# Attention phase: per-head output transpose and store split into four column quarters, and the per-head weight load split into ten column slices

A Trainium2 kernel in raw Bass for eight cores, reviewed for correctness before it was run.

## The reference

~~~python
import numpy as np
import jax
import jax.numpy as jnp
def _softmax(x, axis=-1):
    return jax.nn.softmax(x, axis=axis)
def _gelu(x):
    return jax.nn.gelu(x, approximate=True)
def _silu(x):
    return jax.nn.silu(x)
def _sigmoid(x):
    return jax.nn.sigmoid(x)
def _layernorm(x, axis=-1, eps=1e-5):
    m = jnp.mean(x, axis=axis, keepdims=True)
    v = jnp.var(x, axis=axis, keepdims=True)
    return (x - m) / jnp.sqrt(v + eps)
def _scatter_add(tgt, idx, src, axis=0):
    return tgt.at[idx].add(src)
def _segment_sum(src, seg, n):
    return jax.ops.segment_sum(src, seg, n)
kernel_name = 'mk_recurrent_d1_jaxref_2048_70be0d'
def setup_inputs(seed: int = 0):
    np.random.seed(seed)
    _w = jnp.asarray
    def _L0_attn_setup():
        import jax, jax.numpy as jnp
        import numpy as np
        import math
        DIM = 2048
        NH = 16
        Q_RANK = 1536
        KV_RANK = 512
        D_NOPE = 128
        D_ROPE = 64
        D_V = 128
        EPS = 1e-06
        B, S = (2, 2048)
        THETA = 10000.0
        def _rms_norm(x, w):
            return x * jax.lax.rsqrt(jnp.mean(x * x, axis=-1, keepdims=True) + EPS) * w
        def _rope_cos_sin(seq_len, d):
            inv_freq = 1.0 / THETA ** (jnp.arange(0, d, 2, dtype=jnp.float32) / d)
            t = jnp.arange(seq_len, dtype=jnp.float32)
            freqs = jnp.outer(t, inv_freq)
            return (jnp.cos(freqs), jnp.sin(freqs))
        def _apply_rope(x, cos, sin):
            x1 = x[..., 0::2]
            x2 = x[..., 1::2]
            c = cos[None, :, None, :]
            s = sin[None, :, None, :]
            o1 = x1 * c - x2 * s
            o2 = x1 * s + x2 * c
            return jnp.stack([o1, o2], axis=-1).reshape(x.shape)
        if __name__ == '__main__':
            inp = setup_inputs()
            y = jax.jit(reference)(**inp)
            print(y.shape, y.dtype)
        key = jax.random.key(seed)
        ks = jax.random.split(key, 10)
        sd = 0.02
        return {'x': jax.random.normal(ks[0], (B, S, DIM), dtype=jnp.float32), 'wq_down': jax.random.normal(ks[1], (Q_RANK, DIM), dtype=jnp.float32) * sd, 'wq_up': jax.random.normal(ks[2], (NH * D_NOPE, Q_RANK), dtype=jnp.float32) * sd, 'wq_rope': jax.random.normal(ks[3], (NH * D_ROPE, Q_RANK), dtype=jnp.float32) * sd, 'q_norm_w': jnp.ones((Q_RANK,), dtype=jnp.float32), 'wkv_down': jax.random.normal(ks[4], (KV_RANK, DIM), dtype=jnp.float32) * sd, 'kv_norm_w': jnp.ones((KV_RANK,), dtype=jnp.float32), 'wkv_up': jax.random.normal(ks[5], (NH * (D_NOPE + D_V), KV_RANK), dtype=jnp.float32) * sd, 'wk_rope': jax.random.normal(ks[6], (D_ROPE, DIM), dtype=jnp.float32) * sd, 'wo': jax.random.normal(ks[7], (DIM, NH * D_V), dtype=jnp.float32) * sd}
    _L0_attn_in = _L0_attn_setup()
    def _L0_ffn_setup():
        import jax, jax.numpy as jnp
        import numpy as np
        HIDDEN = 2048
        INTER = 5632
        B, S = (2, 2048)
        def _ternary(key, shape):
            return jax.random.randint(key, shape, -1, 2).astype(jnp.float32)
        key = jax.random.key(seed)
        ks = jax.random.split(key, 7)
        x = jax.random.normal(ks[0], (B, S, HIDDEN), dtype=jnp.float32)
        gate_w = _ternary(ks[1], (INTER, HIDDEN))
        up_w = _ternary(ks[2], (INTER, HIDDEN))
        down_w = _ternary(ks[3], (HIDDEN, INTER))
        gate_s = jax.random.uniform(ks[4], (INTER,), minval=0.01, maxval=0.1, dtype=jnp.float32)
        up_s = jax.random.uniform(ks[5], (INTER,), minval=0.01, maxval=0.1, dtype=jnp.float32)
        down_s = jax.random.uniform(ks[6], (HIDDEN,), minval=0.01, maxval=0.1, dtype=jnp.float32)
        return {'x': x, 'gate_w': gate_w, 'up_w': up_w, 'down_w': down_w, 'gate_s': gate_s, 'up_s': up_s, 'down_s': down_s}
    _L0_ffn_in = _L0_ffn_setup()
    _d = {
        "L0_attn_x": _L0_attn_in["x"],
        "L0_attn_wq_down": _L0_attn_in["wq_down"],
        "L0_attn_wq_up": _L0_attn_in["wq_up"],
        "L0_attn_wq_rope": _L0_attn_in["wq_rope"],
        "L0_attn_q_norm_w": _L0_attn_in["q_norm_w"],
        "L0_attn_wkv_down": _L0_attn_in["wkv_down"],
        "L0_attn_kv_norm_w": _L0_attn_in["kv_norm_w"],
        "L0_attn_wkv_up": _L0_attn_in["wkv_up"],
        "L0_attn_wk_rope": _L0_attn_in["wk_rope"],
        "L0_attn_wo": _L0_attn_in["wo"],
        "L0_ffn_gate_w": _L0_ffn_in["gate_w"],
        "L0_ffn_up_w": _L0_ffn_in["up_w"],
        "L0_ffn_down_w": _L0_ffn_in["down_w"],
        "L0_ffn_gate_s": _L0_ffn_in["gate_s"],
        "L0_ffn_up_s": _L0_ffn_in["up_s"],
        "L0_ffn_down_s": _L0_ffn_in["down_s"],
    }
    _x0 = _d["L0_attn_x"]
    _d["L0_attn_x"] = jax.random.normal(jax.random.fold_in(jax.random.key(seed), 1), (4, 4096, 2048), dtype=_x0.dtype)
    del _x0
    return _d
def reference(L0_attn_x, L0_attn_wq_down, L0_attn_wq_up, L0_attn_wq_rope, L0_attn_q_norm_w, L0_attn_wkv_down, L0_attn_kv_norm_w, L0_attn_wkv_up, L0_attn_wk_rope, L0_attn_wo, L0_ffn_gate_w, L0_ffn_up_w, L0_ffn_down_w, L0_ffn_gate_s, L0_ffn_up_s, L0_ffn_down_s):
    def _L0_attn_ref(x, wq_down, wq_up, wq_rope, q_norm_w, wkv_down, kv_norm_w, wkv_up, wk_rope, wo):
        import jax, jax.numpy as jnp
        import numpy as np
        import math
        DIM = 2048
        NH = 16
        Q_RANK = 1536
        KV_RANK = 512
        D_NOPE = 128
        D_ROPE = 64
        D_V = 128
        EPS = 1e-06
        B, S = (2, 2048)
        THETA = 10000.0
        def _rms_norm(x, w):
            return x * jax.lax.rsqrt(jnp.mean(x * x, axis=-1, keepdims=True) + EPS) * w
        def _rope_cos_sin(seq_len, d):
            inv_freq = 1.0 / THETA ** (jnp.arange(0, d, 2, dtype=jnp.float32) / d)
            t = jnp.arange(seq_len, dtype=jnp.float32)
            freqs = jnp.outer(t, inv_freq)
            return (jnp.cos(freqs), jnp.sin(freqs))
        def _apply_rope(x, cos, sin):
            x1 = x[..., 0::2]
            x2 = x[..., 1::2]
            c = cos[None, :, None, :]
            s = sin[None, :, None, :]
            o1 = x1 * c - x2 * s
            o2 = x1 * s + x2 * c
            return jnp.stack([o1, o2], axis=-1).reshape(x.shape)
        if __name__ == '__main__':
            inp = setup_inputs()
            y = jax.jit(reference)(**inp)
            print(y.shape, y.dtype)
        bs, seq_len, _ = x.shape
        q_c = _rms_norm(x @ wq_down.T, q_norm_w)
        q_nope = (q_c @ wq_up.T).reshape(bs, seq_len, NH, D_NOPE)
        q_pe = (q_c @ wq_rope.T).reshape(bs, seq_len, NH, D_ROPE)
        kv_c = _rms_norm(x @ wkv_down.T, kv_norm_w)
        kv_up = (kv_c @ wkv_up.T).reshape(bs, seq_len, NH, D_NOPE + D_V)
        k_nope = kv_up[..., :D_NOPE]
        v = kv_up[..., D_NOPE:]
        k_rope_shared = (x @ wk_rope.T).reshape(bs, seq_len, 1, D_ROPE)
        cos, sin = _rope_cos_sin(seq_len, D_ROPE)
        q_pe = _apply_rope(q_pe, cos, sin)
        k_rope_shared = _apply_rope(k_rope_shared, cos, sin)
        k_rope = jnp.broadcast_to(k_rope_shared, (bs, seq_len, NH, D_ROPE))
        q = jnp.concatenate([q_nope, q_pe], axis=-1)
        k = jnp.concatenate([k_nope, k_rope], axis=-1)
        scale = 1.0 / math.sqrt(D_NOPE + D_ROPE)
        scores = jnp.einsum('bqhd,bkhd->bhqk', q, k) * scale
        causal = jnp.tril(jnp.ones((seq_len, seq_len), dtype=bool))
        scores = jnp.where(causal[None, None], scores, -jnp.inf)
        probs = jax.nn.softmax(scores.astype(jnp.float32), axis=-1).astype(q.dtype)
        out = jnp.einsum('bhqk,bkhd->bqhd', probs, v)
        out = out.reshape(bs, seq_len, NH * D_V)
        return out @ wo.T
    def _L0_ffn_ref(x, gate_w, up_w, down_w, gate_s, up_s, down_s):
        import jax, jax.numpy as jnp
        import numpy as np
        HIDDEN = 2048
        INTER = 5632
        B, S = (2, 2048)
        def _ternary(key, shape):
            return jax.random.randint(key, shape, -1, 2).astype(jnp.float32)
        b, s, h = x.shape
        xf = x.reshape(b * s, h)
        g = jnp.einsum('th,ih->ti', xf, gate_w) * gate_s
        u = jnp.einsum('th,ih->ti', xf, up_w) * up_s
        hdn = jax.nn.silu(g) * u
        out = jnp.einsum('ti,hi->th', hdn, down_w) * down_s
        return out.reshape(b, s, -1)
    x = L0_attn_x
    xn = _layernorm(x, axis=-1)
    s = _L0_attn_ref(xn, L0_attn_wq_down, L0_attn_wq_up, L0_attn_wq_rope, L0_attn_q_norm_w, L0_attn_wkv_down, L0_attn_kv_norm_w, L0_attn_wkv_up, L0_attn_wk_rope, L0_attn_wo)
    g = _silu(_L0_ffn_ref(xn, L0_ffn_gate_w, L0_ffn_up_w, L0_ffn_down_w, L0_ffn_gate_s, L0_ffn_up_s, L0_ffn_down_s))
    x = x + s * g
    return x
~~~

## The kernel before

This version passed the check below.

Parts that the change does not touch are left out, as marked.

~~~python
import math
import numpy as np
import ml_dtypes
from contextlib import ExitStack
import concourse.bass as bass
import concourse.mybir as mybir
from concourse.bass_utils import run_bass_kernel_spmd
F32 = mybir.dt.float32
BF16 = mybir.dt.bfloat16
AF = mybir.ActivationFunctionType
ALU = mybir.AluOpType
AX = mybir.AxisListType
BF = ml_dtypes.bfloat16
B_, S, D = 4, 4096, 2048
NH, DN, DR, DV = 16, 128, 64, 128
QR, KVR, INTER = 1536, 512, 5632
NDC = D // 128
NRQ = QR // 128
NRKV = KVR // 128
NIC = INTER // 128
SCALE = 1.0 / math.sqrt(DN + DR)
EPS_LN, EPS_RMS = 1e-5, 1e-6
NEG = -1.0e30
THETA = 10000.0
OWN = S // 2
NB = OWN // 128
VS = 132
def _own_rows(par):
    return np.concatenate([np.arange(128) + (2 * i + par) * 128 for i in range(NB)])
def _angles(positions):
    invf = THETA ** (-np.arange(0, DR, 2, dtype=np.float64) / DR)
    ang = np.asarray(positions, dtype=np.float64)[None, :] * invf[:, None]
    return np.cos(ang).astype(np.float32), np.sin(ang).astype(np.float32)
def _tiles(mat, rows, cols):
    r, c = mat.shape
    return np.ascontiguousarray(
        mat.reshape(r // rows, rows, c // cols, cols).transpose(2, 1, 0, 3)
        .reshape(c // cols * rows, r // rows * cols))
def _prep(inputs):
    a = lambda x: np.ascontiguousarray(np.asarray(x, dtype=np.float32))
# ... lines 41 to 47 left out
    w["wqr"] = _tiles(wqr[perm].T, 128, 256)
    kvu = a(inputs["L0_attn_wkv_up"]).reshape(NH, DN + DV, KVR)
    qu = a(inputs["L0_attn_wq_up"]).reshape(NH, DN, QR)
    ups = []
    for h in range(NH):
        ups.append(np.concatenate([_tiles(kvu[h, :DN].T, 128, 128), _tiles(kvu[h, DN:].T, 128, 128),
                                   _tiles(qu[h].T, 128, 128)], axis=1))
    w["wup"] = np.concatenate(ups, axis=0)
    w["woP"] = _tiles(a(inputs["L0_attn_wo"]).T, 128, 512)
    w["gateP"] = _tiles(a(inputs["L0_ffn_gate_w"]).T, 128, 128)
    w["upP"] = _tiles(a(inputs["L0_ffn_up_w"]).T, 128, 128)
    w["downP"] = _tiles(a(inputs["L0_ffn_down_w"]).T, 128, 512)
    w["qnw"] = a(a(inputs["L0_attn_q_norm_w"]).reshape(NRQ, 128).T)
    w["kvnw"] = a(a(inputs["L0_attn_kv_norm_w"]).reshape(NRKV, 128).T)
    w["gs"] = a(a(inputs["L0_ffn_gate_s"]).reshape(NIC, 128).T)
    w["us"] = a(a(inputs["L0_ffn_up_s"]).reshape(NIC, 128).T)
    w["ds"] = a(np.broadcast_to(a(inputs["L0_ffn_down_s"])[None, :], (128, D)))
    w["ident16"] = np.eye(128, dtype=BF)
    w["ident32"] = np.eye(128, dtype=np.float32)
    x = np.asarray(inputs["L0_attn_x"], dtype=np.float32)
    maps, metas = [], []
    for c in range(8):
        b, par = c // 2, c % 2
        own, oth = _own_rows(par), _own_rows(1 - par)
        rows = np.concatenate([own, oth])
        m = dict(w)
        m["xk"] = np.ascontiguousarray(x[b][rows])
        cos, sin = _angles(rows)
        m["csk"] = np.ascontiguousarray(np.concatenate([cos, cos, -sin, sin], axis=0))
        m["csq"] = np.ascontiguousarray(np.concatenate([np.tile(cos[:, :OWN], (4, 1)),
                                                        np.tile(sin[:, :OWN], (4, 1))], axis=0))
        q, k = np.arange(128)[:, None], np.arange(128)[None, :]
        tri = np.where(k <= q, 0.0, NEG)
        far = np.full((128, 128), 0.0 if par == 1 else NEG)
        m["mask"] = np.concatenate([tri, far], axis=1).astype(BF)
        maps.append(m)
        metas.append(own)
    return maps, metas
class KB:
    SEMS = (["ph", "p", "v", "a", "g", "qc", "wa0", "wa1", "wa2", "xb0", "xb1", "xb2", "xst0", "xst1", "cs0", "cs1",
             "kst", "qst0", "qst1", "qst2", "qst3", "wr0", "wr1", "wr2", "wr3", "csq",
             "kv0", "kv1", "kv2", "kv3", "kv4", "kv5", "kv6", "kv7", "wu0", "wu1", "qp0", "qp1",
             "ot0", "ot1", "ost0", "ost1", "dcast"]
            + [f"t{i}" for i in range(7)] + [f"xt{z}{t}" for z in range(4) for t in range(2)] + [f"wq{z}" for z in range(6)]
            + ["cc", "cx0", "cx1", "cot", "gw0", "gw1", "dw0", "dw1", "dw2", "wo", "x0", "x1", "out0", "out1"])
    SELF = -1
    COMPUTE = ("ph", "p", "v", "a", "g")
    LATE = ("dcast",)
    def __init__(self):
        self.dry = True
        self.n = {s: 0 for s in self.SEMS}
        self.ms = {}
        self.sh = {}
        self.lastwait = {}
    def inc(self, instr, sem, k=1):
        self.n[sem] += k
        if not self.dry:
            instr.then_inc(self.sh[sem], k)
    def mark(self, key, sem):
        if self.dry:
            self.ms[key] = self.n[sem]
    def due(self, eng, sem, val):
        if val is None or val <= 0:
            return None
        k = (id(eng), sem)
        if self.lastwait.get(k, -1) >= val:
            return None
        self.lastwait[k] = val
        return val
    def wait(self, eng, sem, key):
        if self.dry:
            return
        val = self.n[sem] if key == self.SELF else self.ms.get(key)
        val = self.due(eng, sem, val)
        if val is not None:
            eng.wait_ge(self.sh[sem], val)
    def go(self, eng, make, waits, sem, key=None, k=1):
        if self.dry:
            self.n[sem] += k
            if key is not None:
                self.ms[key] = self.n[sem]
            return
        left = []
        for ws, wk in waits:
            val = self.n[ws] if wk == self.SELF else self.ms.get(wk)
            val = self.due(eng, ws, val)
            if val is not None:
                left.append((ws, val))
        for ws, val in left[:-1]:
            eng.wait_ge(self.sh[ws], val)
# ... lines 138 to 144 left out
class DryEng:
    def __getattr__(self, name):
        return lambda *a, **k: _DryInstr()
def r3(ap2d, nchunks):
    return ap2d.rearrange("p (a f) -> p a f", a=nchunks)
LAG = 6
NX = 3
NP, NPT, NS = 5, 7, 3
BORDER = [15, 0, 14, 1, 13, 2, 12, 3, 11, 4, 10, 5, 9, 6, 8, 7]
def build():
    nc = bass.Bass("TRN2", target_bir_lowering=False)
    dt = lambda name, shape, dtype, kind: nc.dram_tensor(name, shape, dtype, kind=kind).ap()
# ... lines 157 to 164 left out
    wqr_d = dt("wqr", [4 * 128, NRQ * 256], F32, ein)
    wup_d = dt("wup", [NH * 128, 20 * 128], F32, ein)
    wo_d = dt("woP", [4 * 128, NH * 512], F32, ein)
    gate_d = dt("gateP", [NIC * 128, D], F32, ein)
    up_d = dt("upP", [NIC * 128, D], F32, ein)
# ... lines 170 to 180 left out
    qpscr = dt("qpscr", [8 * 128, OWN], BF16, "Internal")
    oscr = dt("oscr", [4 * 128, NH * 512], BF16, "Internal")
    d16 = dt("d16", [4 * 128, NIC * 512], BF16, "Internal")
    wo16 = dt("wo16", [4 * 128, NH * 512], BF16, "Internal")
    kb = KB()
    SELF = KB.SELF
    with ExitStack() as gctx:
        sbt = lambda n, sh, d: gctx.enter_context(nc.sbuf_tensor(n, sh, d))
# ... lines 189 to 191 left out
        mask = sbt("mask_s", [128, 256], BF16)
        scq = sbt("scq", [128, NB], F32)
        for s in KB.SEMS:
            kb.sh[s] = gctx.enter_context(nc.semaphore("sem_" + s))
        blk = gctx.enter_context(nc.Block())
        on = {"sync": blk.sync, "gpsimd": blk.gpsimd, "tensor": blk.tensor,
              "vector": blk.vector, "scalar": blk.scalar}
        own_sem = {"sync": None, "gpsimd": "g", "tensor": "p", "vector": "v", "scalar": "a"}
        phase_idx = [0]
        def run_phase(sections):
            def wrap(name, fn):
                def g(e):
                    if not kb.dry and phase_idx[0]:
                        e.wait_ge(kb.sh["ph"], 5 * phase_idx[0])
                    pre = dict(kb.n)
                    fn(e)
                    for s_ in KB.SEMS:
                        if s_ not in KB.COMPUTE and s_ not in KB.LATE and kb.n[s_] != pre[s_]:
                            kb.wait(e, s_, SELF)
                    if own_sem[name]:
# ... lines 212 to 226 left out
        sbr = lambda n, sh, d: rctx.enter_context(nc.sbuf_tensor(n, sh, d))
        qraw = sbr("qraw", [128, NRQ * OWN], BF16)
        kro = sbr("kro", [128, S], BF16)
        with ExitStack() as ctx:
            sb = lambda n, sh, d: ctx.enter_context(nc.sbuf_tensor(n, sh, d))
            ps = lambda n, sh, d: ctx.enter_context(nc.psum_tensor(n, sh, d))
# ... lines 233 to 256 left out
            CSEQ = [8, 9, 0, 10, 1, 11, 2, 12, 3, 13, 4, 14, 5, 15, 6, 7]
            NC = len(CSEQ)
            LNS = 2 * NC
            def sched():
# ... lines 261 to 264 left out
                pend = {}
                for n, c in enumerate(CSEQ):
                    jobs = ([("q", 0), ("q", 1), ("q", 2), ("kv", 0), ("kv", 1), ("kr", 0),
                             ("q", 3), ("q", 4), ("q", 5)] if c < 8 else [("kv", 0), ("kv", 1), ("kr", 0)])
# ... lines 269 to 288 left out
            EV = sched()
# ... lines 290 to 347 left out
            def a_gp(e):
                H = NDC * KVR // 2
# ... lines 350 to 354 left out
                H = NDC * 256
# ... lines 356 to 392 left out
            def a_tensor(e):
# ... lines 394 to 397 left out
                for ev_ in EV:
                    if ev_[0] == "job":
# ... lines 400 to 406 left out
                        if job[0] == "kv":
                            kb.wait(e, "v", f"a_ka_{n - 2}")
                        else:
                            pk = order_mm.get(bank_of[(n,) + job] - 3)
                            if pk:
                                kb.wait(e, "v", f"a_ev_{pk}")
                        bk = bank(n, job)
                        X = xt[n % 4]
                        for z in range(1 if job[0] == "kr" else 2):
                            for dc in range(NDC):
                                if job[0] == "kv":
                                    k0 = dc * KVR + (job[1] * 2 + z) * 128
                                    wt = wkvd[:, k0:k0 + 128]
                                elif job[0] == "kr":
                                    wt = wkr[:, dc * 128:(dc + 1) * 128]
                                else:
                                    k0 = job[1] * NDC * 256 + dc * 256 + z * 128
                                    wt = wqd[:, k0:k0 + 128]
# ... lines 425 to 429 left out
                    elif ev_[0] in ("kb", "qc"):
# ... lines 431 to 433 left out
                        if ev_[0] == "kb":
                            kb.wait(e, "g", f"a_kadd_{n}")
                            mm_ = e.matmul(ps_st[:, 0:256], ones[:], acck[1][:, 0:256], start=True, stop=True)
                        else:
                            kb.wait(e, "g", f"a_add_{n}_5")
                            for tt in range(2):
# ... lines 440 to 444 left out
                        kb.mark(f"a_{ev_[0]}_{n}", "p")
            def newton(e, n, tag, cols, out_ap, mul):
                u, w, r0, t2 = (c_[:] for c_ in cols)
                kb.go(e, lambda: e.tensor_tensor(t2, r0, r0, ALU.mult), [("a", f"a_r0_{tag}_{n}"), ("v", SELF)], "v")
                kb.go(e, lambda: e.tensor_tensor(t2, t2, u, ALU.mult), [("v", SELF)], "v")
                kb.go(e, lambda: e.tensor_scalar(t2, t2, -0.5 * mul, 1.5 * mul, ALU.mult, ALU.add), [("v", SELF)], "v")
                kb.go(e, lambda: e.tensor_tensor(out_ap, r0, t2, ALU.mult), [("v", SELF)], "v", f"a_rs_{tag}_{n}")
            def a_vec(e):
                kb.go(e, lambda: e.memset(ones[:], 1.0), [], "v", "a_ones")
                kb.go(e, lambda: e.memset(kro[64:128, :], 0.0), [], "v")
                for ev_ in EV:
                    if ev_[0] == "L1":
# ... lines 457 to 463 left out
                        kb.go(e, lambda: e.bn_aggr(mv[sl][:], st6[sl][:]), [("v", SELF)], "v")
                        kb.go(e, lambda: e.tensor_scalar(ln[sl][:, 0:1], mv[sl][:, 1:2], EPS_LN, None,
                                                         ALU.add, ALU.bypass), [("v", SELF)], "v")
                        kb.go(e, lambda: e.reciprocal(ln[sl][:, 1:2], ln[sl][:, 0:1]),
# ... lines 468 to 480 left out
                    elif ev_[0] == "job":
# ... lines 482 to 484 left out
                        if job[0] == "q":
                            kb.wait(e, "qc", "a_consts")
                            r = job[1]
                            dst = r3(qraw[:], NRQ)[:, 2 * r:2 * r + 2, c * 256:(c + 1) * 256]
                            wt = qnw[:, 2 * r:2 * r + 2].unsqueeze(2).broadcast_to([128, 2, 256])
                            kb.go(e, lambda: e.tensor_tensor(dst, r3(bk[:], 2), wt, ALU.mult),
                                  [("a", f"a_sq_{n}_q_{r}")], "v", f"a_ev_{(n,) + job}")
                        elif job[0] == "kr":
# ... lines 493 to 499 left out
                    elif ev_[0] in ("kb", "qc"):
                        n = ev_[1]
                        u, w, dim, N = ((nu, nr, KVR, 256) if ev_[0] == "kb" else (sqc[0], sqc[1], QR, 2))
                        kb.go(e, lambda: e.tensor_scalar(u[:], ps_st[:, 0:N], 1.0 / dim, EPS_RMS,
                                                         ALU.mult, ALU.add),
# ... lines 505 to 524 left out
            def a_scalar(e):
                for ev_ in EV:
# ... lines 527 to 538 left out
                                                      bias=ln[tt % NX][:, 5:6], scale=ln[tt % NX][:, 4:5]),
                              [("v", f"a_ln_{n}_{t}")], "a", f"a_xn_{n}_{t}")
                    elif ev_[0] == "job":
                        _, n, job = ev_
                        if job[0] == "kr":
                            continue
                        nm, r = job
                        bk = bank(n, job)
                        if nm == "kv":
                            dst = acck[r]
                            w_ = [("p", f"a_kb_{n - 1}")]
                        elif r == 0:
                            dst = accq
                            w_ = [("p", f"a_qc_{q_prev[n]}")]
                        else:
                            dst = sq[r % 2]
                            w_ = [("g", sq_prev[(n, r)])]
                        kb.go(e, lambda: e.activation(dst[:], bk[:], AF.Square),
                              w_ + [("p", f"a_mm_{n}_{job}")], "a", f"a_sq_{n}_{nm}_{r}")
                    elif ev_[0] in ("kb", "qc"):
                        n = ev_[1]
                        w, r0 = (nr, nr) if ev_[0] == "kb" else (sqc[1], sqc[2])
                        kb.go(e, lambda: e.activation(r0[:], w[:], AF.Sqrt),
                              [("v", f"a_w1_{ev_[0]}_{n}")], "a", f"a_r0_{ev_[0]}_{n}")
            run_phase([("sync", a_sync), ("gpsimd", a_gp), ("tensor", a_tensor),
                       ("vector", a_vec), ("scalar", a_scalar)])
        bctx = gctx.enter_context(ExitStack())
        sbb = lambda n, sh, d: bctx.enter_context(nc.sbuf_tensor(n, sh, d))
        kvcn = sbb("kvcn", [128, NRKV * S], BF16)
        wup = [sbb(f"wup{i}", [128, 20 * 128], BF16) for i in range(2)]
        def load_wup(e, h):
            kb.inc(e.dma_start(out=wup[h % 2][:], in_=wup_d[h * 128:(h + 1) * 128, :]), f"wu{h % 2}", 16)
            kb.mark(f"b_wu_{h}", f"wu{h % 2}")
        with ExitStack() as ctx:
            sb = lambda n, sh, d: ctx.enter_context(nc.sbuf_tensor(n, sh, d))
            ps = lambda n, sh, d: ctx.enter_context(nc.psum_tensor(n, sh, d))
            wqr = [sb(f"wqr{i}", [128, NRQ * 256], BF16) for i in range(4)]
            cq = sb("cq", [128, OWN], F32)
            sn = sb("sn", [128, OWN], F32)
            rp = [[sb(f"rp{i}_{j}", [128, 512], F32) for j in range(4)] for i in range(2)]
            qst = [[sb(f"qst{i}_{z}", [128, 512], BF16) for z in range(2)] for i in range(2)]
            ps_r = [ps(f"ps_r{i}", [128, 512], F32) for i in range(6)]
            def r_sync(e):
                kb.inc(e.dma_start(out=cq[:], in_=csq_d[0:128, :]), "csq", 16)
                kb.inc(e.dma_start(out=sn[:], in_=csq_d[128:256, :]), "csq", 16)
                kb.mark("r_cs", "csq")
                for c in range(8):
                    kb.inc(e.dma_start(out=r3(kvcn[:], NRKV)[:, :, c * 512:(c + 1) * 512],
                                       in_=r3(kvscr[c * 128:(c + 1) * 128, :], NRKV)), f"kv{c}", 16)
                    kb.mark(f"r_kv_{c}", f"kv{c}")
            def r_gp(e):
                for hg in range(4):
                    kb.inc(e.dma_start(out=wqr[hg][:], in_=wqr_d[hg * 128:(hg + 1) * 128, :]), f"wr{hg}", 16)
                    kb.mark(f"r_w_{hg}", f"wr{hg}")
                    if hg < 2:
                        load_wup(e, hg)
                for hg in range(4):
                    for c in range(4):
                        u = hg * 4 + c
                        kb.wait(e, f"qst{(u % 2) * 2}", f"r_st_{u - 2}_0")
                        kb.wait(e, f"qst{(u % 2) * 2 + 1}", f"r_st_{u - 2}_1")
                        R = rp[u % 2]
# ... lines 601 to 618 left out
            def r_vec(e):
                kb.wait(e, "csq", "r_cs")
                for hg in range(4):
                    for c in range(4):
                        u = hg * 4 + c
                        R = rp[u % 2]
                        cc, ss = cq[:, c * 512:(c + 1) * 512], sn[:, c * 512:(c + 1) * 512]
                        E, O = ps_r[(u % 3) * 2], ps_r[(u % 3) * 2 + 1]
# ... lines 627 to 644 left out
        with ExitStack() as ctx:
            sb = lambda n, sh, d: ctx.enter_context(nc.sbuf_tensor(n, sh, d))
            ps = lambda n, sh, d: ctx.enter_context(nc.psum_tensor(n, sh, d))
            kk = [sb(f"kk{i}", [128, S], BF16) for i in range(2)]
            vv = [sb(f"vv{i}", [128, 32 * VS], BF16) for i in range(2)]
            qn = [sb(f"qn{i}", [128, OWN], BF16) for i in range(2)]
            qp = [sb(f"qp{i}", [128, OWN], BF16) for i in range(2)]
            pp = [sb(f"pp{i}", [128, 1024], BF16) for i in range(NP)]
            pt = [sb(f"pt{i}", [128, 1024], BF16) for i in range(NPT)]
            ost = [sb(f"ost{i}", [128, OWN], BF16) for i in range(2)]
            ot = [sb(f"ot{i}", [128, OWN], BF16) for i in range(2)]
            oacc = [sb(f"oacc{i}", [128, VS], F32) for i in range(4)]
            nmx = [sb(f"nmx{i}", [128, 1], F32) for i in range(8)]
            bia = [sb(f"bia{i}", [128, 1], F32) for i in range(8)]
            fac = [sb(f"fac{i}", [128, 1], F32) for i in range(8)]
            linv = [sb(f"linv{i}", [128, 1], F32) for i in range(4)]
            ps_s = [ps(f"ps_s{i}", [128, 1024], F32) for i in range(NS)]
            ps_o = [ps(f"ps_o{i}", [128, 512], F32) for i in range(2)]
            UNITS = []
            for h in range(NH):
                for oi, i in enumerate(BORDER):
                    ns = i // 4 + 1
                    for s_ in range(ns):
                        UNITS.append((h, i, s_, ns, h * NB + oi))
            NU = len(UNITS)
            PER_H = NU // NH
            PIECES = []
            for c in range(2):
                PIECES += [("q", 2 * c), ("k", 2 * c), ("k", 2 * c + 4), ("v", 2 * c), ("v", 2 * c + 4)]
            NPC = len(PIECES)
            AT = {}
            for k in range(NPC):
                AT.setdefault(LAG + 2 + k * (PER_H - LAG - 2) // NPC, []).append(k)
            LASTU = {h: (h + 1) * PER_H - 1 for h in range(NH)}
            def width(i, s_, ns):
                return 512 if s_ < ns - 1 else 128 * (i % 4 + 1)
            def steps():
                ev = [("piece", 0, k) for k in range(NPC)]
                for n in range(NU + LAG + 1):
                    if n >= LAG + 1:
                        ev.append(("merge", n - LAG - 1))
                    if n < NU:
                        ev.append(("S", n))
                    if n >= LAG and n - LAG < NU:
                        ev.append(("PV", n - LAG))
                    if n < NU and UNITS[n][0] + 1 < NH:
                        ev += [("piece", UNITS[n][0] + 1, k) for k in AT.get(n % PER_H, [])]
                return ev
            EV = steps()
            ring, freed = {}, []
            for ev_ in EV:
                if ev_[0] in ("S", "piece"):
                    ring[ev_] = len(freed)
                    freed.append(f"b_exp_{ev_[1]}" if ev_[0] == "S" else f"b_ue_{ev_[1]}_{ev_[2]}")
            def buf(ev_):
                return ps_s[ring[ev_] % NS]
            def emptied(ev_):
                k = ring[ev_] - NS
                return freed[k] if k >= 0 else None
            def b_sync(e):
                ot_next = 0
                for n in range(NU + LAG + 5):
                    if n < NU:
                        h, i, s_, ns, _ = UNITS[n]
                        w2 = 2 * width(i, s_, ns)
                        kb.wait(e, "a", f"b_exp_{n}")
                        kb.wait(e, "p", f"b_pv_{n - NPT}")
                        s_t = f"t{n % NPT}"
                        kb.inc(e.dma_start_transpose(out=r3(pt[n % NPT][:, 0:w2], w2 // 128),
                                                     in_=pp[n % NP][:, 0:w2]), s_t, 16)
                        kb.mark(f"b_t_{n}", s_t)
                    if ot_next < NH and n >= LASTU[ot_next] + LAG + 4:
                        h = ot_next
                        kb.wait(e, "g", f"b_on_{h * NB + NB - 1}")
                        kb.wait(e, f"ost{h % 2}", f"b_ost_{h - 2}")
                        kb.inc(e.dma_start_transpose(out=r3(ot[h % 2][:], NB), in_=ost[h % 2][:]), f"ot{h % 2}", 16)
                        kb.mark(f"b_ot_{h}", f"ot{h % 2}")
                        ot_next += 1
            def b_gp(e):
                for i in range(2):
                    kb.go(e, lambda: e.memset(qp[i][64:128, :], 0.0), [("g", SELF)], "g")
                    kb.go(e, lambda: e.memset(r3(vv[i][:], 32)[:, :, 128:129], 1.0), [("g", SELF)], "g", "b_init")
                def load_qp(h):
                    for z in range(2):
                        row = ((h // 4) * 2 + z) * 128 + 32 * (h % 4)
                        kb.inc(e.dma_start(out=qp[h % 2][z * 32:(z + 1) * 32, :],
                                           in_=qpscr[row:row + 32, :]), f"qp{h % 2}", 16)
                    kb.mark(f"b_qp_{h}", f"qp{h % 2}")
                load_qp(0)
                load_qp(1)
                def store_o(h):
                    kb.wait(e, f"ot{h % 2}", f"b_ot_{h}")
                    dst = oscr.rearrange("(g p) (h f) -> p g h f", p=128, h=NH)
                    kb.inc(e.dma_start(out=dst[:, :, h, :], in_=r3(ot[h % 2][:], 4)), f"ost{h % 2}", 16)
                    kb.mark(f"b_ost_{h}", f"ost{h % 2}")
                for h in range(NH):
                    for oi, i in enumerate(BORDER):
                        row = h * NB + oi
                        if oi == 0:
                            kb.wait(e, f"ot{h % 2}", f"b_ot_{h - 2}")
                        kb.go(e, lambda: e.tensor_scalar(ost[h % 2][:, i * 128:(i + 1) * 128],
                                                         oacc[row % 4][:, 0:128], linv[row % 4][:], None,
                                                         ALU.mult, ALU.bypass),
                              [("g", SELF), ("v", f"b_li_{row}")], "g", f"b_on_{row}")
                        if oi == 1 and h + 2 < NH:
                            kb.wait(e, "p", f"b_pc_{h}_{NPC - 1}")
                            load_wup(e, h + 2)
                        if oi == 2 and 1 <= h and h + 1 < NH:
                            kb.wait(e, "p", f"b_s_{LASTU[h - 1]}")
                            load_qp(h + 1)
                        if oi == 6 and h >= 1:
                            store_o(h - 1)
                store_o(NH - 1)
            def b_tensor(e):
                for c in range(8):
                    kb.wait(e, f"kv{c}", f"r_kv_{c}")
                for ev_ in EV:
                    if ev_[0] == "piece":
                        _, h, k = ev_
                        kind, c0 = PIECES[k]
                        kb.wait(e, f"wu{h % 2}", f"b_wu_{h}")
                        kb.wait(e, "a", emptied(ev_))
                        W = wup[h % 2]
                        for z in range(2):
                            c = c0 + z
                            bk = buf(ev_)[:, z * 512:(z + 1) * 512]
                            if kind == "q":
                                for r in range(NRQ):
                                    mm_ = e.matmul(bk, W[:, (8 + r) * 128:(9 + r) * 128],
                                                   qraw[:, r * OWN + c * 512:r * OWN + (c + 1) * 512],
                                                   start=(r == 0), stop=(r == NRQ - 1))
                            elif kind == "k":
                                for r in range(NRKV):
                                    mm_ = e.matmul(bk, W[:, r * 128:(r + 1) * 128],
                                                   kvcn[:, r * S + c * 512:r * S + (c + 1) * 512],
                                                   start=(r == 0), stop=(r == NRKV - 1))
                            else:
                                for u in range(4):
                                    for r in range(NRKV):
                                        k0 = r * S + (c * 4 + u) * 128
                                        mm_ = e.matmul(bk[:, u * 128:(u + 1) * 128], kvcn[:, k0:k0 + 128],
                                                       W[:, (4 + r) * 128:(5 + r) * 128],
                                                       start=(r == 0), stop=(r == NRKV - 1))
                        kb.inc(mm_, "p")
                        kb.mark(f"b_pc_{h}_{k}", "p")
                    elif ev_[0] == "S":
                        n = ev_[1]
                        h, i, s_, ns, _ = UNITS[n]
                        w = width(i, s_, ns)
                        if n % PER_H == 0:
                            kb.wait(e, "a", f"b_ue_{h}_{NPC - 1}")
# ... lines 796 to 798 left out
                        P = r3(buf(ev_)[:], 2)
                        diag = s_ == ns - 1
                        qs = slice(i * 128, (i + 1) * 128)
                        ks = [slice(z * OWN + s_ * 512, z * OWN + s_ * 512 + w) for z in range(2)]
                        for z in range(2):
                            e.matmul(P[:, z, 0:w], qn[h % 2][:, qs], kk[h % 2][:, ks[z]],
# ... lines 805 to 814 left out
                    elif ev_[0] == "PV":
                        n = ev_[1]
                        h, i, s_, ns, _ = UNITS[n]
                        w = width(i, s_, ns)
                        kb.wait(e, f"t{n % NPT}", f"b_t_{n}")
                        kb.wait(e, "v", f"b_mg_{n - 2}")
                        nt = w // 128
                        V = r3(vv[h % 2][:], 32)
                        for j in range(2 * nt):
                            kt = (j // nt) * NB + s_ * 4 + j % nt
                            mm_ = e.matmul(ps_o[n % 2][:, 0:129], pt[n % NPT][:, j * 128:(j + 1) * 128],
                                           V[:, kt, 0:129], start=(j == 0), stop=(j == 2 * nt - 1))
                        kb.inc(mm_, "p")
                        kb.mark(f"b_pv_{n}", "p")
            def b_vec(e):
                for ev_ in EV:
                    if ev_[0] == "S":
                        n = ev_[1]
                        h, i, s_, ns, _ = UNITS[n]
                        w = width(i, s_, ns)
                        kb.wait(e, "a", f"b_exp_{n - 7}")
                        kb.go(e, lambda: e.tensor_reduce(nmx[n % 8][:], r3(buf(ev_)[:], 2)[:, :, 0:w],
                                                         AX.XY, ALU.max, negate=True),
                              [("p", f"b_s_{n}")], "v")
                        if s_ == 0:
                            kb.go(e, lambda: e.tensor_scalar(bia[n % 8][:], nmx[n % 8][:], scq[:, i:i + 1],
                                                             None, ALU.mult, ALU.bypass),
                                  [("v", SELF)], "v", f"b_bia_{n}")
                        else:
                            kb.go(e, lambda: e.tensor_scalar(bia[n % 8][:], nmx[n % 8][:], scq[:, i:i + 1],
                                                             bia[(n - 1) % 8][:], ALU.mult, ALU.min),
                                  [("v", SELF)], "v", f"b_bia_{n}")
                    elif ev_[0] == "merge":
                        n = ev_[1]
                        h, i, s_, ns, row = UNITS[n]
                        A = oacc[row % 4]
                        O = ps_o[n % 2]
                        if s_ == 0:
                            kb.wait(e, "g", f"b_on_{row - 4}")
                            kb.go(e, lambda: e.tensor_copy(A[:, 0:129], O[:, 0:129]),
                                  [("p", f"b_pv_{n}")], "v", f"b_mg_{n}")
                        else:
                            kb.go(e, lambda: e.scalar_tensor_tensor(A[:, 0:129], A[:, 0:129], fac[n % 8][:],
                                                                    O[:, 0:129], ALU.mult, ALU.add),
                                  [("p", f"b_pv_{n}"), ("a", f"b_fac_{n}"), ("v", SELF)], "v", f"b_mg_{n}")
                        if s_ == ns - 1:
                            kb.go(e, lambda: e.reciprocal(linv[row % 4][:], A[:, 128:129]),
                                  [("v", SELF)], "v", f"b_li_{row}")
            def b_scalar(e):
                for ev_ in EV:
                    if ev_[0] == "S":
                        n = ev_[1]
                        h, i, s_, ns, _ = UNITS[n]
                        w = width(i, s_, ns)
                        if n >= NP:
                            kb.wait(e, f"t{(n - NP) % NPT}", f"b_t_{n - NP}")
                        kb.go(e, lambda: e.activation(r3(pp[n % NP][:, 0:2 * w], 2),
                                                      r3(buf(ev_)[:], 2)[:, :, 0:w], AF.Exp,
                                                      bias=bia[n % 8][:], scale=scq[:, i:i + 1]),
                              [("v", f"b_bia_{n}")], "a", f"b_exp_{n}")
# ... lines 875 to 879 left out
                    elif ev_[0] == "piece":
                        _, h, k = ev_
                        kind, c = PIECES[k]
                        if k == 0 and h >= 2:
                            kb.wait(e, "p", f"b_pv_{LASTU[h - 2]}")
                        if kind == "q":
                            dst, src = qn[h % 2][:, c * 512:(c + 2) * 512], buf(ev_)[:]
                        elif kind == "k":
                            dst, src = kk[h % 2][:, c * 512:(c + 2) * 512], buf(ev_)[:]
                        else:
                            dst, src = r3(vv[h % 2][:], 32)[:, c * 4:(c + 2) * 4, 0:128], r3(buf(ev_)[:], 8)
                        kb.go(e, lambda: e.activation(dst, src, AF.Copy), [("p", f"b_pc_{h}_{k}")], "a",
                              f"b_ue_{h}_{k}")
            run_phase([("sync", b_sync), ("gpsimd", b_gp), ("tensor", b_tensor),
# ... lines 894 to 896 left out
        with ExitStack() as ctx:
            sb = lambda n, sh, d: ctx.enter_context(nc.sbuf_tensor(n, sh, d))
            ps = lambda n, sh, d: ctx.enter_context(nc.psum_tensor(n, sh, d))
            hdn = sb("hdn", [128, NIC * 1024], BF16)
            xc = [sb(f"xc{i}", [128, NDC * 512], BF16) for i in range(2)]
            oc = sb("oc", [128, NH * 512], BF16)
            gw = [sb(f"gw{i}", [128, D], BF16) for i in range(2)]
            uw = [sb(f"uw{i}", [128, D], BF16) for i in range(2)]
            dw = [sb(f"dw{i}", [128, 4 * 512], BF16) for i in range(3)]
            wo = sb("wo_s", [128, NH * 512], BF16)
            gs = sb("gs_s", [128, NIC], F32)
            us = sb("us_s", [128, NIC], F32)
# ... lines 909 to 913 left out
            NGU = NIC * 2
            def c_sync(e):
# ... lines 916 to 921 left out
                q = 0
                kb.wait(e, "dcast", "c_cast")
                for g in range(4):
                    kb.wait(e, "p", f"c_wo_{g - 1}_3")
                    kb.inc(e.dma_start(out=oc[:], in_=oscr[g * 128:(g + 1) * 128, :]), "cot", 16)
                    kb.mark(f"c_o_{g}", "cot")
                    if g == 1:
# ... lines 929 to 933 left out
                    for db in range(4):
                        for pc in range(11):
# ... lines 936 to 941 left out
                            if pc == 2:
                                kb.wait(e, "p", f"c_wo_{g}_{db - 1}" if db else f"c_wo_{g - 1}_3")
                                kb.inc(e.dma_start(out=wo[:], in_=wo16[db * 128:(db + 1) * 128, :]), "wo", 16)
                                kb.mark(f"c_wol_{g}_{db}", "wo")
# ... lines 946 to 1106 left out
_BUILD_CACHE = {}
# ... lines 1108 to 1118 left out
~~~

## The change

The change breaks up two large per-head transfers of the attention phase so that they no longer hold up the small per-unit transposes. The attention output of a head is transposed and stored in four 512-column quarters, each as soon as its four query blocks are normalised. Each quarter gets its own `ot` and `ost` semaphore. The next weights in `wup` arrive as ten 256-column slices issued over rows 1 to 10 of a head.

~~~diff
--- before.py
+++ after.py
@@ -86,9 +86,9 @@
 class KB:
     SEMS = (["ph", "p", "v", "a", "g", "qc", "wa0", "wa1", "wa2", "xb0", "xb1", "xb2", "xst0", "xst1", "cs0", "cs1",
              "kst", "qst0", "qst1", "qst2", "qst3", "wr0", "wr1", "wr2", "wr3", "csq",
              "kv0", "kv1", "kv2", "kv3", "kv4", "kv5", "kv6", "kv7", "wu0", "wu1", "qp0", "qp1",
-             "ot0", "ot1", "ost0", "ost1", "dcast"]
+             "ot0", "ot1", "ot2", "ot3", "ost0", "ost1", "ost2", "ost3", "dcast"]
             + [f"t{i}" for i in range(7)] + [f"xt{z}{t}" for z in range(4) for t in range(2)] + [f"wq{z}" for z in range(6)]
             + ["cc", "cx0", "cx1", "cot", "gw0", "gw1", "dw0", "dw1", "dw2", "wo", "x0", "x1", "out0", "out1"])
     SELF = -1
     COMPUTE = ("ph", "p", "v", "a", "g")
@@ -565,10 +565,11 @@
         bctx = gctx.enter_context(ExitStack())
         sbb = lambda n, sh, d: bctx.enter_context(nc.sbuf_tensor(n, sh, d))
         kvcn = sbb("kvcn", [128, NRKV * S], BF16)
         wup = [sbb(f"wup{i}", [128, 20 * 128], BF16) for i in range(2)]
-        def load_wup(e, h):
-            kb.inc(e.dma_start(out=wup[h % 2][:], in_=wup_d[h * 128:(h + 1) * 128, :]), f"wu{h % 2}", 16)
+        def load_wup(e, h, part=None):
+            cols = slice(0, 2560) if part is None else slice(part * 256, (part + 1) * 256)
+            kb.inc(e.dma_start(out=wup[h % 2][:, cols], in_=wup_d[h * 128:(h + 1) * 128, cols]), f"wu{h % 2}", 16)
             kb.mark(f"b_wu_{h}", f"wu{h % 2}")
         with ExitStack() as ctx:
             sb = lambda n, sh, d: ctx.enter_context(nc.sbuf_tensor(n, sh, d))
             ps = lambda n, sh, d: ctx.enter_context(nc.psum_tensor(n, sh, d))
@@ -675,8 +676,12 @@
             AT = {}
             for k in range(NPC):
                 AT.setdefault(LAG + 2 + k * (PER_H - LAG - 2) // NPC, []).append(k)
             LASTU = {h: (h + 1) * PER_H - 1 for h in range(NH)}
+            LASTROW = {}
+            for n, (h, i, s_, ns, row) in enumerate(UNITS):
+                LASTROW[h, row - h * NB] = n
+            QUARTERS = {3: (7, 4), 0: (7, 7), 2: (15, 4), 1: (15, 7)}
             def width(i, s_, ns):
                 return 512 if s_ < ns - 1 else 128 * (i % 4 + 1)
             def steps():
                 ev = [("piece", 0, k) for k in range(NPC)]
@@ -701,10 +706,13 @@
             def emptied(ev_):
                 k = ring[ev_] - NS
                 return freed[k] if k >= 0 else None
             def b_sync(e):
-                ot_next = 0
-                for n in range(NU + LAG + 5):
+                turn = {}
+                for h in range(NH):
+                    for q, (oi, late) in QUARTERS.items():
+                        turn.setdefault(LASTROW[h, oi] + LAG + late, []).append((h, q))
+                for n in range(NU + LAG + 8):
                     if n < NU:
                         h, i, s_, ns, _ = UNITS[n]
                         w2 = 2 * width(i, s_, ns)
                         kb.wait(e, "a", f"b_exp_{n}")
@@ -712,15 +720,14 @@
                         s_t = f"t{n % NPT}"
                         kb.inc(e.dma_start_transpose(out=r3(pt[n % NPT][:, 0:w2], w2 // 128),
                                                      in_=pp[n % NP][:, 0:w2]), s_t, 16)
                         kb.mark(f"b_t_{n}", s_t)
-                    if ot_next < NH and n >= LASTU[ot_next] + LAG + 4:
-                        h = ot_next
-                        kb.wait(e, "g", f"b_on_{h * NB + NB - 1}")
-                        kb.wait(e, f"ost{h % 2}", f"b_ost_{h - 2}")
-                        kb.inc(e.dma_start_transpose(out=r3(ot[h % 2][:], NB), in_=ost[h % 2][:]), f"ot{h % 2}", 16)
-                        kb.mark(f"b_ot_{h}", f"ot{h % 2}")
-                        ot_next += 1
+                    for h, q in turn.get(n, []):
+                        kb.wait(e, "g", f"b_on_{h * NB + QUARTERS[q][0]}")
+                        kb.wait(e, f"ost{q}", f"b_ost_{h - 2}_{q}")
+                        cols = slice(q * 512, (q + 1) * 512)
+                        kb.inc(e.dma_start_transpose(out=r3(ot[h % 2][:, cols], 4), in_=ost[h % 2][:, cols]), f"ot{q}", 16)
+                        kb.mark(f"b_ot_{h}_{q}", f"ot{q}")
             def b_gp(e):
                 for i in range(2):
                     kb.go(e, lambda: e.memset(qp[i][64:128, :], 0.0), [("g", SELF)], "g")
                     kb.go(e, lambda: e.memset(r3(vv[i][:], 32)[:, :, 128:129], 1.0), [("g", SELF)], "g", "b_init")
@@ -731,31 +738,35 @@
                                            in_=qpscr[row:row + 32, :]), f"qp{h % 2}", 16)
                     kb.mark(f"b_qp_{h}", f"qp{h % 2}")
                 load_qp(0)
                 load_qp(1)
-                def store_o(h):
-                    kb.wait(e, f"ot{h % 2}", f"b_ot_{h}")
-                    dst = oscr.rearrange("(g p) (h f) -> p g h f", p=128, h=NH)
-                    kb.inc(e.dma_start(out=dst[:, :, h, :], in_=r3(ot[h % 2][:], 4)), f"ost{h % 2}", 16)
-                    kb.mark(f"b_ost_{h}", f"ost{h % 2}")
+                def store_o(h, quarters):
+                    for q in quarters:
+                        kb.wait(e, f"ot{q}", f"b_ot_{h}_{q}")
+                        kb.inc(e.dma_start(out=oscr[q * 128:(q + 1) * 128, h * 512:(h + 1) * 512],
+                                           in_=ot[h % 2][:, q * 512:(q + 1) * 512]), f"ost{q}", 16)
+                        kb.mark(f"b_ost_{h}_{q}", f"ost{q}")
                 for h in range(NH):
                     for oi, i in enumerate(BORDER):
                         row = h * NB + oi
                         if oi == 0:
-                            kb.wait(e, f"ot{h % 2}", f"b_ot_{h - 2}")
+                            for q in range(4):
+                                kb.wait(e, f"ot{q}", f"b_ot_{h - 2}_{q}")
                         kb.go(e, lambda: e.tensor_scalar(ost[h % 2][:, i * 128:(i + 1) * 128],
                                                          oacc[row % 4][:, 0:128], linv[row % 4][:], None,
                                                          ALU.mult, ALU.bypass),
                               [("g", SELF), ("v", f"b_li_{row}")], "g", f"b_on_{row}")
-                        if oi == 1 and h + 2 < NH:
+                        if 1 <= oi <= 10 and h + 2 < NH:
                             kb.wait(e, "p", f"b_pc_{h}_{NPC - 1}")
-                            load_wup(e, h + 2)
+                            load_wup(e, h + 2, oi - 1)
                         if oi == 2 and 1 <= h and h + 1 < NH:
                             kb.wait(e, "p", f"b_s_{LASTU[h - 1]}")
                             load_qp(h + 1)
                         if oi == 6 and h >= 1:
-                            store_o(h - 1)
-                store_o(NH - 1)
+                            store_o(h - 1, (2, 1))
+                        if oi == 14:
+                            store_o(h, (3, 0))
+                store_o(NH - 1, (2, 1))
             def b_tensor(e):
                 for c in range(8):
                     kb.wait(e, f"kv{c}", f"r_kv_{c}")
                 for ev_ in EV:
~~~

## The check

The check is the build for the chip, then a run in the instruction-level simulator with its race detector on. The run must end, and the outputs must be finite and agree with the reference within bounds. The ways it can end:

A. it passes
B. a data race: two accesses to the same memory (SBUF, PSUM or DRAM) that nothing orders, a PSUM bank conflict among them
C. a semaphore race: a wait that different increments can meet, or an increment or clear that is not ordered with a wait and can change what the wait sees
D. deadlock or hang: instructions wait on each other for ever, whether the build finds the cycle, the simulator stops, or the run times out
E. NaN or inf turns up in an output or on the way
F. wrong values: finite, but they differ from the reference by more than the check allows
G. a read of memory that was never written or still holds another tile's data, or an access out of bounds
H. the build refuses the kernel: no space, an operand or instruction that the hardware rules do not allow, or a check of the builder such as low-precision accumulation
I. the chip stops the program with an error

## The review, before the run

**Quarter readiness.** With `BORDER`, quarter 3 (i=12..15) is written at oi 0, 2, 4, 6 and quarter 0 at oi 1, 3, 5, 7. Quarter 2 is written at oi 8, 10, 12, 14 and quarter 1 at oi 9, 11, 13, 15. The waits on `b_on` of row 7 and row 15 cover them. Safe.

**Layout.** The old store put `ot[p, g*512+f]` at `oscr[g*128+p, h*512+f]`. The new slices `oscr[q*128:(q+1)*128, h*512:(h+1)*512]` do the same. The transpose of 512 columns into `r3(..., 4)` keeps the chunk order. Safe.

**Loop bounds.** `LASTROW` is 19 for oi 7 and 39 for oi 15, so the turns fall at offsets 29, 32, 49 and 52 from a head's first unit. The last turn is 639+6+7=652, inside `range(NU + LAG + 8)`, which ends at 653. Safe.

**Deadlock.** At offset 29 sync waits for row 7, which needs PV 19, issued at tensor step 25. GpSimd's `store_o(h - 1, (2, 1))` before row 7 needs sync offsets 9 and 12 of the same head. `store_o(h, (3, 0))` at oi 14 needs offsets 29 and 32, and these ask only for row 7. No cycle.

**`wup` slices.** 10 × 256 = 2560 columns. A reload adds 160 to `wu{h%2}`, and the last mark is the total, so the tensor waits for all ten. The first slice waits for `b_pc_{h}_{NPC-1}`, after the tensor passed its wait for `b_wu_h`. Slice 9 follows row 10 (unit 27), well before the pieces of head h+2 start at offset 8 of head h+1. Several DMAs under one total is safe.

**`ost` tiles and `ot` semaphores.** Transpose (h+1, q) needs `b_on` of row 7 or 15 of head h+1. GpSimd issues that row after its waits on `b_ot_{h}_{q}`: oi 14 of head h for q=3,0, and oi 6 of head h+1 for q=2,1. So the next increment of `ot{q}` always follows the wait on the previous one. GpSimd also rewrites `ost[h%2]` only after those waits. Safe.

**`ost` semaphores.** These deserve the least trust. The old names were `ost{h%2}`: store h came after transpose h, which came after the wait on store h-2, the previous increment of that semaphore. Only one store per semaphore could be outstanding.

Now `ost{q}` counts every head, while the staging tile is still `ot[h % 2]`. Store h brings `ost{q}` to 16(h+1). Sync waits with `kb.wait(e, f"ost{q}", f"b_ost_{h - 2}_{q}")`, a value of 16(h-1), meant to prove that stores 0..h-2 landed.

Store h-1 is issued after transpose (h-1, q), whose own wait covers only store h-3. GpSimd never waits on `ost{q}` inside the phase. So no wait on `ost{q}` orders the completion of store h-2 before the issue of store h-1, nor the increments of store h-1 after the wait.

Take h=2, q=3. Store (0,3) is issued at oi 14 of head 0 and store (1,3) at oi 14 of head 1. Sync waits for `ost3 >= 16` at offset 29 of head 2, when both may have counted. If store 0 were still in flight when store 1 counts, ten increments from store 0 and six from store 1 would meet 16 while part of `ot[0]` is still being read, and the transpose would then overwrite it.

The Trainium skill's DMA page says that completion is not FIFO per issuing engine and that two in-flight DMAs sharing a semaphore can satisfy a wait early. It asks for one semaphore per in-flight slot. Here the slots are (h%2, q), eight of them, on four semaphores.

In simulated time the stores lie about 40 units apart, so values should come out right. A happens-before detector should object. If it treats one queue's DMAs as completing in order, the version passes. Of the other slot semaphores visible in the file, `t` and `qst` keep the one-outstanding discipline, and `qp` and `wu` count several DMAs but only one reload at a time, waited for by its total.

**Numerics, space, uninitialised reads.** Arithmetic and tiles are unchanged. The list grows to 82 semaphores. The phase end waits on all `ost` totals before `oscr` is read.

A 0.28, B 0.06, C 0.60, D 0.02, E 0.00, F 0.01, G 0.01, H 0.02, I 0.00

Forecast: C

## The result

The version failed with a semaphore race.

~~~text
SemaphoreRace: SP (I-7149) waits for semaphore $144 sem_ost2 >= 224, which can be met by Pool (I-7943) (incremented it to 224) and also by Pool (I-7983) (incremented it to 240): on hardware the wait may pass after either.
~~~

## The repair

A later version passed the same check. Against the failing version:

~~~diff
--- before.py
+++ after.py
@@ -81,20 +81,20 @@
         far = np.full((128, 128), 0.0 if par == 1 else NEG)
         m["mask"] = np.concatenate([tri, far], axis=1).astype(BF)
         maps.append(m)
         metas.append(own)
     return maps, metas
 class KB:
     SEMS = (["ph", "p", "v", "a", "g", "qc", "wa0", "wa1", "wa2", "xb0", "xb1", "xb2", "xst0", "xst1", "cs0", "cs1",
              "kst", "qst0", "qst1", "qst2", "qst3", "wr0", "wr1", "wr2", "wr3", "csq",
              "kv0", "kv1", "kv2", "kv3", "kv4", "kv5", "kv6", "kv7", "wu0", "wu1", "qp0", "qp1",
-             "ot0", "ot1", "ot2", "ot3", "ost0", "ost1", "ost2", "ost3", "dcast"]
-            + [f"t{i}" for i in range(7)] + [f"xt{z}{t}" for z in range(4) for t in range(2)] + [f"wq{z}" for z in range(6)]
+             "dcast"]
+            + [f"t{i}" for i in range(7)] + [f"{k}{z}{q}" for k in ("ot", "ost") for z in range(2) for q in range(4)] + [f"xt{z}{t}" for z in range(4) for t in range(2)] + [f"wq{z}" for z in range(6)]
             + ["cc", "cx0", "cx1", "cot", "gw0", "gw1", "dw0", "dw1", "dw2", "wo", "x0", "x1", "out0", "out1"])
     SELF = -1
     COMPUTE = ("ph", "p", "v", "a", "g")
     LATE = ("dcast",)
     def __init__(self):
         self.dry = True
         self.n = {s: 0 for s in self.SEMS}
         self.ms = {}
         self.sh = {}
@@ -717,46 +717,46 @@
                         w2 = 2 * width(i, s_, ns)
                         kb.wait(e, "a", f"b_exp_{n}")
                         kb.wait(e, "p", f"b_pv_{n - NPT}")
                         s_t = f"t{n % NPT}"
                         kb.inc(e.dma_start_transpose(out=r3(pt[n % NPT][:, 0:w2], w2 // 128),
                                                      in_=pp[n % NP][:, 0:w2]), s_t, 16)
                         kb.mark(f"b_t_{n}", s_t)
                     for h, q in turn.get(n, []):
                         kb.wait(e, "g", f"b_on_{h * NB + QUARTERS[q][0]}")
-                        kb.wait(e, f"ost{q}", f"b_ost_{h - 2}_{q}")
+                        kb.wait(e, f"ost{h % 2}{q}", f"b_ost_{h - 2}_{q}")
                         cols = slice(q * 512, (q + 1) * 512)
-                        kb.inc(e.dma_start_transpose(out=r3(ot[h % 2][:, cols], 4), in_=ost[h % 2][:, cols]), f"ot{q}", 16)
-                        kb.mark(f"b_ot_{h}_{q}", f"ot{q}")
+                        kb.inc(e.dma_start_transpose(out=r3(ot[h % 2][:, cols], 4), in_=ost[h % 2][:, cols]), f"ot{h % 2}{q}", 16)
+                        kb.mark(f"b_ot_{h}_{q}", f"ot{h % 2}{q}")
             def b_gp(e):
                 for i in range(2):
                     kb.go(e, lambda: e.memset(qp[i][64:128, :], 0.0), [("g", SELF)], "g")
                     kb.go(e, lambda: e.memset(r3(vv[i][:], 32)[:, :, 128:129], 1.0), [("g", SELF)], "g", "b_init")
                 def load_qp(h):
                     for z in range(2):
                         row = ((h // 4) * 2 + z) * 128 + 32 * (h % 4)
                         kb.inc(e.dma_start(out=qp[h % 2][z * 32:(z + 1) * 32, :],
                                            in_=qpscr[row:row + 32, :]), f"qp{h % 2}", 16)
                     kb.mark(f"b_qp_{h}", f"qp{h % 2}")
                 load_qp(0)
                 load_qp(1)
                 def store_o(h, quarters):
                     for q in quarters:
-                        kb.wait(e, f"ot{q}", f"b_ot_{h}_{q}")
+                        kb.wait(e, f"ot{h % 2}{q}", f"b_ot_{h}_{q}")
                         kb.inc(e.dma_start(out=oscr[q * 128:(q + 1) * 128, h * 512:(h + 1) * 512],
-                                           in_=ot[h % 2][:, q * 512:(q + 1) * 512]), f"ost{q}", 16)
-                        kb.mark(f"b_ost_{h}_{q}", f"ost{q}")
+                                           in_=ot[h % 2][:, q * 512:(q + 1) * 512]), f"ost{h % 2}{q}", 16)
+                        kb.mark(f"b_ost_{h}_{q}", f"ost{h % 2}{q}")
                 for h in range(NH):
                     for oi, i in enumerate(BORDER):
                         row = h * NB + oi
                         if oi == 0:
                             for q in range(4):
-                                kb.wait(e, f"ot{q}", f"b_ot_{h - 2}_{q}")
+                                kb.wait(e, f"ot{h % 2}{q}", f"b_ot_{h - 2}_{q}")
                         kb.go(e, lambda: e.tensor_scalar(ost[h % 2][:, i * 128:(i + 1) * 128],
                                                          oacc[row % 4][:, 0:128], linv[row % 4][:], None,
                                                          ALU.mult, ALU.bypass),
                               [("g", SELF), ("v", f"b_li_{row}")], "g", f"b_on_{row}")
                         if 1 <= oi <= 10 and h + 2 < NH:
                             kb.wait(e, "p", f"b_pc_{h}_{NPC - 1}")
                             load_wup(e, h + 2, oi - 1)
                         if oi == 2 and 1 <= h and h + 1 < NH:
                             kb.wait(e, "p", f"b_s_{LASTU[h - 1]}")
~~~

## Why

**The fault.** The change renamed the store semaphores from `ost{h%2}` to `ost{q}`. The staging tile stayed double-buffered by head, as `ot[h % 2]`. Each quarter therefore has two staging slots and one semaphore that counts the stores of both.

**The numbers.** Each `store_o` adds 16 to `ost{q}` for its head, so the store of head h takes it to 16(h+1). Before transposing head h, sync runs `kb.wait(e, f"ost{q}", f"b_ost_{h - 2}_{q}")`, which is a wait for 16(h-1).

The message has `sem_ost2 >= 224`. Since 224 = 16·14, this is the mark of head 13, waited for before the quarter-2 transpose of head 15. The increment to 224 is the store of head 13, and the increment to 240 is the store of head 14.

**Why both are in flight.**
- In GpSimd's code, `store_o(h - 1, (2, 1))` at `oi == 6` issues head 13's store during head 14 and head 14's store during head 15.
- GpSimd does not wait on any `ost` semaphore between them.
- Sync first waits for `b_on` of row 15 of head 15, since `QUARTERS` gives `2: (15, 4)`. GpSimd issues that row after `oi == 6` of the same head, so head 14's store is already issued when sync reaches the `ost2` wait.
- The `ot2` wait before head 14's store covers the transpose of head 14, and the `ost2` wait before that transpose asks for the stores up to head 12, not head 13.

Nothing therefore makes the store of head 13 finish before head 14's store begins to count. With 208 already reached, ten increments of head 13's store and six of head 14's make 224 while part of head 13's store still reads `ot[1]`. The transpose of head 15 can then overwrite that quarter.

**Why the old form passed.** With `ost{h%2}`, the next increment after store h-2 was store h. That store waits for transpose h, and sync issues transpose h only after its wait for store h-2. One store per semaphore was in flight.

**The repair.** The cure is in the lines that use `ost{h % 2}{q}`: the increment and mark in `store_o`, the wait in `b_sync`, and the eight new `ost` names in `SEMS`. On `ost12` the wait for head 13's store becomes 16·7 = 112. The next increment is head 15's own store, which cannot be issued until after that wait. This restores a real ordering and does not merely silence the check.

The same repair splits `ot{q}` into `ot{h % 2}{q}`. The ordering of `ot{q}` already held by code: transpose (h+1, q) needs a row that GpSimd issues after its wait for transpose (h, q). Those lines look unnecessary for this fault, but no run shows the `ost` split alone (not run).

The quarter schedule, `LASTROW`, the longer sync loop and the ten-slice `wup` load are unchanged in the passing version, so they are not the cause.

**Not settled.** The tool names one wait. By the code, the waits of the other quarters and of heads 2 to 14 have the same form. Those of quarters 2 and 1 in the earlier heads, for example, differ from the reported one in one way. After each earlier store of these quarters, GpSimd issues `wup` slices at `oi` 7 to 10 in the same pass of its head loop, and the tensor engine waits for them before the next head's store of that quarter can be issued. After head 13's store `h + 2 < NH` is false and no slice follows. Whether the detector counts such a wait as an order is not shown. Why head 15, quarter 2 was the one reported is not shown. Whether a data race on `ot` would also have been reported is not shown either.

## On a chip

It could do harm: the Trainium skill's DMA page says that two DMAs in flight on one semaphore can meet a wait before the first has landed, and here the transpose would then overwrite a quarter of `ot` that a store still reads, putting wrong attention values in `oscr`. By the code, the two stores are about one head (40 units) apart, so the first would have to be very late; no chip run is shown.

## The review in hindsight

The review was right. The deciding step was comparing the index of the semaphore with the index of the buffer: "Here the slots are (h%2, q), eight of them, on four semaphores." It then asked what orders store h-1 against the wait for store h-2, and found that the transpose before store h-1 is one "whose own wait covers only store h-3" and that GpSimd never waits on `ost{q}` inside the phase. Contrasting this with the old `ost{h%2}` chain showed exactly which ordering the rename had dropped.

Its worked case was head 2, quarter 3, while the tool named the wait for 224 on `sem_ost2`, which is head 15, quarter 2. Both are two consecutive stores counted by one semaphore; no message shows that the wait of head 2 was also found to race.

Its clearance of the `wup` slices agrees with the passing repair, which keeps them. Its clearance of `ot{q}` is sound by the code but was not tested alone, because the repair split that semaphore as well.

## What to carry to other kernels

When a transfer is split into parts and its semaphores are renamed, compare the index of each semaphore with the index of the buffer slot it guards; a double-buffered tile with four parts has eight slots. For each wait, find the next increment of that semaphore and name the line that keeps it from being issued until the wait has passed. If the next increment belongs to the other buffer, no such line exists and nothing makes the earlier DMA finish before that increment's DMA is issued, the wait may be met by the wrong DMA, even when the two are far apart in time.
